# A change to a kernel

A Trainium2 kernel in Tile for eight cores. Each change is traced through the code before it is run; then its result is given, and at the end why.

## The inputs

From the reference program:

~~~python
kernel_name = 'mk_recurrent_d1_jaxref_r8_866521'
~~~

The reference program's inputs, by name, type and shape, before any split over the cores:

~~~text
L0_attn_x: bfloat16 [4, 1024, 128]
L0_attn_w_qkv: bfloat16 [384, 128]
L0_attn_b_qkv: bfloat16 [384]
L0_attn_w_lepe: bfloat16 [128, 1, 3]
L0_attn_b_lepe: bfloat16 [128]
L0_ffn_g_shared: bfloat16 [128]
L0_ffn_W1_s: bfloat16 [2, 128, 512]
L0_ffn_b1_s: bfloat16 [2, 512]
L0_ffn_W2_s: bfloat16 [2, 512, 128]
L0_ffn_b2_s: bfloat16 [2, 128]
L0_ffn_g_routed: bfloat16 [128]
L0_ffn_W1_r: bfloat16 [8, 128, 512]
L0_ffn_b1_r: bfloat16 [8, 512]
L0_ffn_W2_r: bfloat16 [8, 512, 128]
L0_ffn_b2_r: bfloat16 [8, 128]
L0_ffn_centroids: bfloat16 [128, 8]
~~~

## The kernel

This version passes the check below. Parts that the changes do not touch are left out, as marked.

~~~python
import numpy as np
import ml_dtypes
from contextlib import ExitStack
from concourse import bass, mybir
AF = mybir.ActivationFunctionType
ALU = mybir.AluOpType
AX = mybir.AxisListType
F32 = mybir.dt.float32
BF16 = mybir.dt.bfloat16
I32 = mybir.dt.int32
C = 128
NK = 8
NQ = 4
NH = 16
NG = 4
NR = 8
CAP = 64
SHIFT = 80.0
CAP_MAX = CAP + 0.5
RS_MAX = 2e31
AVW = 5
def input_shard_spec():
    return {"L0_attn_x": (("core_a", "core_b"), None, None)}
def _tables():
# ... lines 25 to 35 left out
        order = np.concatenate([tok + 512 * h, tok + 512 * (1 - h)], axis=1)
# ... lines 37 to 48 left out
    con = np.concatenate([np.eye(128), np.triu(np.ones((128, 128)), 1), np.tile(np.arange(1, CAP + 1), (128, 1))], axis=1)
    return out, ind, con.astype(ml_dtypes.bfloat16)
def kernel(tc, ins, outs):
# ... lines 52 to 58 left out
    def after(a, b):
        tc.add_manual_dep(a.ins, b.ins.name, mybir.DependencyInfo(mybir.DependencyClass.NoSync, mybir.DependencyReason.DATA), reason="order")
    def order(*insts):
        for a, b in zip(insts[1:], insts):
            after(a, b)
# ... lines 64 to 67 left out
    with es:
        P = es.enter_context(tc.sbuf_pool(name="const", bufs=1))
        W2 = es.enter_context(tc.sbuf_pool(name="work", bufs=2))
        PP = es.enter_context(tc.sbuf_pool(name="pp", bufs=6))
        PA = es.enter_context(tc.psum_pool(name="pa", bufs=1))
        es_ps = es.enter_context(ExitStack())
        PS = es_ps.enter_context(tc.psum_pool(name="ps", bufs=3))
        def sbank(shape, dt, name):
            return PS.tile(shape, dt, name=name, tag="s")
        def abank(shape, dt, name):
            return PA.tile(shape, dt, name=name, tag="a")
        def mbank(shape, dt, name):
            return PA.tile(shape, dt, name=name, tag="m")
        x_sb = P.tile([128, NK, C], BF16, name="x_sb")
        xf = x[0, :, :]
        nc.sync.dma_start(out=x_sb[:, 0:4, :], in_=xf[bass.ds(half * 512, 512), :].rearrange("(p t) c -> p t c", t=4))
        nc.sync.dma_start(out=x_sb[:, 4:8, :], in_=xf[bass.ds(oth * 512, 512), :].rearrange("(p t) c -> p t c", t=4))
        con = P.tile([128, 256 + CAP], BF16, name="con")
        nc.scalar.dma_start(out=con[:], in_=con_d[:, :])
        ident, tri, iota = con[:, 0:128], con[:, 128:256], con[:, 256:256 + CAP]
        wq_sb = P.tile([128, 3, C], BF16, name="wq_sb")
        nc.scalar.dma_start(out=wq_sb[:], in_=ins["L0_attn_w_qkv"][:, :].rearrange("(s p) c -> p s c", p=128))
        brow = P.tile([128, 256], BF16, name="brow")
        nc.vector.memset(brow[:], 0.0)
        nc.scalar.dma_start(out=brow[0:1, :], in_=ins["L0_attn_b_qkv"][0:256].unsqueeze(0))
        cent = P.tile([128, 8], BF16, name="cent")
        nc.scalar.dma_start(out=cent[:], in_=ins["L0_ffn_centroids"][:, :])
        vrow = P.tile([42, C], BF16, name="vrow")
        nc.scalar.dma_start(out=vrow[0:8, :], in_=ins["L0_ffn_b1_s"][:, :].rearrange("e (k h) -> (e k) h", h=128))
        nc.scalar.dma_start(out=vrow[40:41, :], in_=ins["L0_ffn_g_shared"][:].unsqueeze(0))
        nc.sync.dma_start(out=vrow[41:42, :], in_=ins["L0_ffn_g_routed"][:].unsqueeze(0))
        nc.sync.dma_start(out=vrow[8:40, :], in_=ins["L0_ffn_b1_r"][:, :].rearrange("e (k h) -> (e k) h", h=128))
        w1 = P.tile([128, 10, 512], BF16, name="w1")
        w2 = P.tile([128, 10, 4, C], BF16, name="w2")
        nc.sync.dma_start(out=w1[:, 0:2, :], in_=ins["L0_ffn_W1_s"][:, :, :].rearrange("e c h -> c e h"))
        tab = P.tile([128, 194], F32, name="tab")
        nc.sync.dma_start(out=tab[:], in_=tab_d[bass.ds(half, 1), :, :].rearrange("o p f -> (o p) f"))
        nc.sync.dma_start(out=w1[:, 2:6, :], in_=ins["L0_ffn_W1_r"][0:4, :, :].rearrange("e c h -> c e h"))
        nc.sync.dma_start(out=w1[:, 6:10, :], in_=ins["L0_ffn_W1_r"][4:8, :, :].rearrange("e c h -> c e h"))
        lrow = P.tile([128, 5], BF16, name="lrow")
        nc.sync.dma_start(out=lrow[:, 0:3], in_=ins["L0_attn_w_lepe"][:, 0, :])
        nc.sync.dma_start(out=lrow[:, 3:4], in_=ins["L0_attn_b_lepe"][:].unsqueeze(1))
        nc.sync.dma_start(out=lrow[:, 4:5], in_=ins["L0_attn_b_qkv"][256:384].unsqueeze(1))
        nc.sync.dma_start(out=w2[:, 0:2, :, :], in_=ins["L0_ffn_W2_s"][:, :, :].rearrange("e (k h) c -> h e k c", h=128))
        nc.sync.dma_start(out=w2[:, 2:10, :, :], in_=ins["L0_ffn_W2_r"][:, :, :].rearrange("e (k h) c -> h e k c", h=128))
        b2 = P.tile([128, C], BF16, name="b2")
        nc.gpsimd.memset(b2[:], 0.0)
        nc.sync.dma_start(out=b2[0:8, :], in_=ins["L0_ffn_b2_r"][:, :])
        nc.sync.dma_start(out=b2[8:10, :], in_=ins["L0_ffn_b2_s"][:, :])
        indt = P.tile([128, 512], BF16, name="indt")
        nc.gpsimd.memset(indt[:], 0.0)
        nc.sync.dma_start(out=indt[0:3, :], in_=ind_d[bass.ds(half, 1), :, :].rearrange("o p f -> (o p) f"))
        nc.scalar.preload_act_table_set("natural_log_exp_and_others")
        ones0 = P.tile([128, 128], BF16, name="ones0")
        nc.vector.memset(ones0[:], 0.0)
        nc.vector.memset(ones0[0:1, :], 1.0)
        ones = P.tile([128, 128], BF16, name="ones")
        nc.vector.memset(ones[:], 1.0)
        kaug = [P.tile([128, NK, 4, 32], BF16, name=f"kaug{g}") for g in range(NG)]
        qauga = P.tile([128, NG, NQ, 4, 32], BF16, name="qauga")
        qaug = [qauga[:, g, :, :, :] for g in range(NG)]
        kTa = P.tile([128, NG, NK, C], BF16, name="kTa")
        kT = [kTa[:, g, :, :] for g in range(NG)]
        qTa = P.tile([128, NG, 512], BF16, name="qTa")
        qT = [qTa[:, g, :] for g in range(NG)]
        sel = P.tile([128, NQ, NR, 128], BF16, name="sel")
        vaug = P.tile([128, NK, NH + AVW - 1, 9], BF16, name="vaug")
        gate = P.tile([128, NQ, 16], BF16, name="gate")
        gT = P.tile([128, NQ, C], BF16, name="gT")
        def zero(eng, ap):
            eng.memset(ap.bitcast(F32), 0.0)
# ... lines 139 to 150 left out
        def warm(n):
            for _ in range(n):
                nc.tensor.matmul(q_bank[:, 1, :, :], lhsT=ones[:], rhs=ones[:].unsqueeze(1).to_broadcast([128, 4, 128]), start=True, stop=True, skip_group_check=True)
# ... lines 154 to 157 left out
        xT = P.tile([128, NQ, C], BF16, name="xT")
# ... lines 159 to 162 left out
        wT = P.tile([128, 384], BF16, name="wT")
# ... lines 164 to 169 left out
        st = P.tile([128, NK, 6], F32, name="st")
        sa = P.tile([128, 12], F32, name="sa")
        sd = P.tile([128, NK], F32, name="sd")
        sv = P.tile([128, NK], F32, name="sv")
        lnv = P.tile([128, 12], F32, name="lnv")
        r = P.tile([128, 12], F32, name="r")
        nb = P.tile([128, 12], F32, name="nb")
        xn = P.tile([128, NK, C], BF16, name="xn")
        xr = P.tile([128, NQ, C], BF16, name="xr")
        xnT = P.tile([128, NK, C], BF16, name="xnT")
        xrS = P.tile([128, NQ, C], BF16, name="xrS")
# ... lines 181 to 190 left out
        nc.scalar.activation(lnv[:], lnv[:], AF.Ln)
        nc.scalar.activation(r[:], lnv[:], AF.Exp, scale=-0.5)
        nb_i = nc.vector.scalar_tensor_tensor(out=nb[:], in0=sa[:], scalar=-0.5, in1=r[:], op0=ALU.mult, op1=ALU.mult)
        for t in range(NK):
            if t == 4:
                nc.gpsimd.tensor_scalar(out=xn[:, t, :], in0=x_sb[:, t, :], scalar1=r[:, t:t + 1], scalar2=nb[:, t:t + 1], op0=ALU.mult, op1=ALU.add)
            elif t < 4:
                xn_i = nc.vector.tensor_scalar(out=xn[:, t, :], in0=x_sb[:, t, :], scalar1=r[:, t:t + 1], scalar2=nb[:, t:t + 1], op0=ALU.mult, op1=ALU.add)
            else:
                nc.scalar.activation(xn[:, t, :], x_sb[:, t, :], AF.Identity, bias=nb[:, t:t + 1], scale=r[:, t:t + 1])
        for t in range(NQ):
            xr_last = nc.gpsimd.tensor_scalar(out=xr[:, t, :], in0=x_sb[:, t, :], scalar1=r[:, 8 + t:9 + t], scalar2=nb[:, 8 + t:9 + t], op0=ALU.mult, op1=ALU.add)
        warm(4)
        vt_ps = mbank([128, 42], BF16, "vt_ps")
        nc.tensor.transpose(vt_ps[:], vrow[:], ident[0:42, 0:42])
        fcols = P.tile([128, 42], F32, name="fcols")
        fc_i = nc.vector.tensor_copy(fcols[:], vt_ps[:])
        lg = mbank([128, 5, 8], F32, "lg")
        for t in range(NQ):
            nc.tensor.matmul(lg[:, t, :], lhsT=xT[:, t, :], rhs=cent[:], start=True, stop=True)
        nc.tensor.matmul(lg[:, 4, :], lhsT=ones[:], rhs=cent[:], start=True, stop=True)
        xt_ps = [sbank([128, 4, C], BF16, "xt_ps"), abank([128, 4, C], BF16, "xt_ps1")]
        for t in range(NK):
            nc.tensor.transpose(xt_ps[t // 4][:, t % 4, :], xn[:, t, :], ident)
        warm(2)
        xnT_i = nc.vector.tensor_copy(xnT[:, 0:4, :], xt_ps[0][:])
        xnT_a = nc.scalar.copy(xnT[:, 4:8, :], xt_ps[1][:])
        k_mm = []
        for t in range(4):
            nc.tensor.matmul(q_ps[:, t, :], lhsT=xnT[:, t, :], rhs=wT[:, 0:128], start=False, stop=True, skip_group_check=True)
        for t in range(NK):
            k_mm.append(nc.tensor.matmul(k_ps[:, t, :], lhsT=xnT[:, t, :], rhs=wT[:, 128:256], start=False, stop=True, skip_group_check=True))
        phk = P.tile([128, NK, NH, 8], F32, name="phk")
        phq = P.tile([128, NQ, NH, 8], F32, name="phq")
        ek = P.tile([128, NK, C], F32, name="ek")
        eq = P.tile([128, NQ, C], F32, name="eq")
        exps = []
        exps.append(nc.scalar.activation(eq[:], q_ps, AF.Exp))
        exps.append(nc.scalar.activation(ek[:], k_ps[:], AF.Exp))
        lcs = P.tile([128, 8], F32, name="lcs")
        sg = P.tile([128, NQ, 8], F32, name="sg")
        m8 = P.tile([128, NQ, 8], F32, name="m8")
        ss = P.tile([128, NQ], F32, name="ss")
        lt = P.tile([128, NQ, 8], F32, name="lt")
        mask = P.tile([128, NQ, 8], BF16, name="mask")
        posm = P.tile([128, NQ, 8], BF16, name="posm")
        d = [nb_i, fc_i, xn_i]
        d.append(nc.vector.tensor_copy(lcs[:], lg[:, 4, :]))
        d.append(nc.vector.tensor_tensor(out=lt[:], in0=lcs[:].unsqueeze(1).to_broadcast([128, NQ, 8]), in1=nb[:, 0:4].unsqueeze(2).to_broadcast([128, NQ, 8]), op=ALU.mult))
        d.append(nc.vector.tensor_tensor(out=sg[:], in0=lg[:, 0:4, :], in1=r[:, 0:4].unsqueeze(2).to_broadcast([128, NQ, 8]), op=ALU.mult))
        d.append(xnT_i)
        d.append(nc.vector.tensor_tensor(out=sg[:], in0=sg[:], in1=lt[:], op=ALU.add))
        sg_i = nc.scalar.activation(sg[:], sg[:], AF.Exp, scale=-1.0)
        order(xnT_a, sg_i, *exps)
        d.append(nc.vector.tensor_scalar_add(sg[:], sg[:], 1.0))
        d.append(nc.vector.reciprocal(sg[:], sg[:]))
        for t in range(NQ):
            d.append(nc.vector.max(out=m8[:, t, :], in_=sg[:, t, :]))
        d.append(nc.vector.tensor_tensor(out=mask[:], in0=sg[:], in1=m8[:, :, 1:2].to_broadcast([128, NQ, 8]), op=ALU.is_ge))
        xr_ps = abank([128, NQ, C], BF16, "xr_ps")
        for t in range(NQ):
            nc.tensor.transpose(xr_ps[:, t, :], xr[:, t, :], ident)
        d.append(nc.vector.tensor_scalar(out=xrS[:], in0=xr_ps[:], scalar1=fcols[:, 40:41], scalar2=None, op0=ALU.mult))
        pos_ps = mbank([128, NQ, 8], F32, "pos_ps")
        pos_i = nc.tensor.matmul(pos_ps[:], lhsT=tri, rhs=mask[:], start=True, stop=True)
        warm(3)
        d.append(nc.vector.tensor_reduce(out=ss[:], in_=sg[:], axis=AX.X, op=ALU.add))
        d.append(nc.vector.reciprocal(ss[:], ss[:]))
        d.append(nc.vector.scalar_tensor_tensor(out=posm[:], in0=pos_ps[:], scalar=1.0, in1=mask[:], op0=ALU.add, op1=ALU.mult))
        def build_sel(o):
            return nc.vector.tensor_tensor(out=sel[:, o::2, :, CAP * o:CAP * o + CAP], in0=iota.unsqueeze(1).unsqueeze(1).to_broadcast([128, 2, NR, CAP]), in1=posm[:, o::2, :].unsqueeze(3).to_broadcast([128, 2, NR, CAP]), op=ALU.is_equal)
        nc.gpsimd.tensor_scalar_min(eq[:], eq[:], 1.0)
        nc.gpsimd.tensor_scalar_min(ek[:], ek[:], 1.0)
        d.append(nc.vector.scalar_tensor_tensor(out=phq[:].rearrange("p t h d -> p t (h d)"), in0=q_ps, scalar=1.0, in1=eq[:], op0=ALU.add, op1=ALU.max))
        d.append(build_sel(0))
        hts = [P.tile([128, 4, 512], BF16, name=f"ht{e}") for e in range(2)]
        htr = [P.tile([128, 4, 4 * CAP], BF16, name=f"htr{e}") for e in range(NR)]
        gelus = []
        def up_mm(e, cp):
            hp = sbank([128, 2, 512], F32, "hp")
            for j in range(2):
                c = 2 * cp + j
                nc.tensor.matmul(hp[:, j, :], lhsT=w1[:, e, 128 * c:128 * c + 128], rhs=xrS[:].rearrange("p t c -> p (t c)"), start=True, stop=True)
            return hp
        def up_act(e, cp, hp):
            for j in range(2):
                c = 2 * cp + j
                i = nc.scalar.activation(hts[e][:, c, :], hp[:, j, :], AF.Gelu, bias=fcols[:, 4 * e + c:4 * e + c + 1])
                if not gelus:
                    for x_ in exps:
                        after(i, x_)
                gelus.append(i)
        es_pe.close()
        es.enter_context(tc.manual_schedule(engines={mybir.EngineType.PE, mybir.EngineType.Activation}))
        xg = P.tile([128, NQ, NR, CAP], BF16, name="xg")
        def gather(t):
            o = CAP * (t % 2)
            xg_ps = (abank if t in (1, 2) else mbank)([128, NR, CAP], F32, "xg_ps")
            nc.tensor.matmul(xg_ps[:], lhsT=xr[:, t, :], rhs=sel[:, t, :, o:o + CAP], start=True, stop=True)
            if t == 2:
                nc.scalar.activation(xg[:, t, :, :], xg_ps[:], AF.Copy, scale=fcols[:, 41:42])
            else:
                d.append(nc.vector.tensor_scalar(out=xg[:, t, :, :], in0=xg_ps[:], scalar1=fcols[:, 41:42], scalar2=None, op0=ALU.mult))
        up_act(0, 0, up_mm(0, 0))
        up_act(0, 1, up_mm(0, 1))
        d.append(build_sel(1))
        hp = up_mm(1, 0)
        gather(2)
        gather(0)
        up_act(1, 0, hp)
        up_act(1, 1, up_mm(1, 1))
        gather(1)
        gather(3)
        d.append(nc.vector.tensor_tensor(out=sg[:], in0=sg[:], in1=mask[:], op=ALU.mult))
        d.append(nc.vector.tensor_tensor(out=gate[:, :, 0:8], in0=sg[:], in1=ss[:].unsqueeze(2).to_broadcast([128, NQ, 8]), op=ALU.mult))
        d.append(nc.vector.scalar_tensor_tensor(out=phk[:].rearrange("p t h d -> p t (h d)"), in0=k_ps[:], scalar=1.0, in1=ek[:], op0=ALU.add, op1=ALU.max))
        order(*d)
        def up_routed(e):
            hp = sbank([128, 4, 4 * CAP], F32, "hr")
            for b in range((1, 2, 2, 1, 0, 0, 0, 0)[e]):
                nc.tensor.matmul(hp[:, 2 * b:2 * b + 2, :], lhsT=ones[:], rhs=ones[:].unsqueeze(1).to_broadcast([128, 4, 128]), start=True, stop=True, skip_group_check=True)
            for c in range(4):
                nc.tensor.matmul(hp[:, c, :], lhsT=w1[:, 2 + e, 128 * c:128 * c + 128], rhs=xg[:, :, e, :], start=True, stop=True)
            for c in range(4):
                j = 8 + 4 * e + c
                gelus.append(nc.scalar.activation(htr[e][:, c, :], hp[:, c, :], AF.Gelu, bias=fcols[:, j:j + 1]))
        sqq = P.tile([128, NQ, NH, 8], F32, name="sqq")
        nq = P.tile([128, NQ, NH], F32, name="nq")
        nc.gpsimd.tensor_tensor(out=sqq[:], in0=phq[:], in1=phq[:], op=ALU.mult)
        for w in (4, 2):
            nc.gpsimd.tensor_tensor(out=sqq[:, :, :, 0:w], in0=sqq[:, :, :, 0:w], in1=sqq[:, :, :, w:2 * w], op=ALU.add)
        nc.gpsimd.tensor_tensor(out=nq[:], in0=sqq[:, :, :, 0], in1=sqq[:, :, :, 1], op=ALU.add)
        sqk = P.tile([128, NK, NH, 8], F32, name="sqk")
        nk = P.tile([128, NK, NH], F32, name="nk")
        mkb = P.tile([128, NH], BF16, name="mkb")
        n = [d[-1],
             nc.vector.tensor_tensor(out=sqk[:], in0=phk[:], in1=phk[:], op=ALU.mult),
             nc.vector.tensor_reduce(out=nk[:], in_=sqk[:], axis=AX.X, op=ALU.add),
             nc.vector.tensor_reduce(out=mkb[:], in_=nk[:].rearrange("p t h -> p h t"), axis=AX.X, op=ALU.max)]
        def norm_a():
            mk_ps = mbank([16, 128], BF16, "mk_ps")
            nc.tensor.transpose(mk_ps[:], mkb[:], ident)
            mkx = P.tile([16, 1], F32, name="mkx")
            i = nc.vector.tensor_reduce(out=mkx[:], in_=mk_ps[:], axis=AX.X, op=ALU.max)
            return [i, nc.vector.tensor_scalar(out=mkd[:], in0=ident[0:16, 0:16], scalar1=mkx[:], scalar2=1.01 / 8, op0=ALU.mult, op1=ALU.mult)]
        mkd = P.tile([16, 16], BF16, name="mkd")
        z = P.tile([128, NQ, NH], F32, name="z")
        y0 = P.tile([128, NQ, NH], F32, name="y0")
        yi = P.tile([128, NQ, NH], F32, name="yi")
        def norm_b():
            mb_ps = mbank([128, NH], F32, "mb_ps")
            nc.tensor.matmul(mb_ps[:], lhsT=ones[0:16, :], rhs=mkd[:], start=True, stop=True)
            return [nc.vector.tensor_tensor(out=z[:], in0=nq[:], in1=mb_ps[:].unsqueeze(1).to_broadcast([128, NQ, NH]), op=ALU.mult),
                    nc.vector.tensor_scalar(out=y0[:].bitcast(I32), in0=z[:].bitcast(I32), scalar1=0.5, scalar2=float(0x1FBD1DF5), op0=ALU.mult, op1=ALU.add),
                    nc.vector.reciprocal(yi[:], y0[:]),
                    nc.vector.tensor_tensor(out=yi[:], in0=yi[:], in1=z[:], op=ALU.mult),
                    nc.vector.tensor_tensor(out=y0[:], in0=y0[:], in1=yi[:], op=ALU.add)]
        def rope(ph, nt, tco, aug, is_q, g):
            src = ph[:, :, 4 * g:4 * g + 4, :]
            t1 = W2.tile([128, nt, 4, 8], F32, name=f"t1_{nt}")
            t2 = W2.tile([128, nt, 4, 8], F32, name=f"t2_{nt}")
            ct = tab[:, tco:tco + nt * 8].rearrange("p (t d) -> p t d", d=8).unsqueeze(2).to_broadcast([128, nt, 4, 8])
            so = tco + nt * 8
            stt = tab[:, so:so + nt * 8].rearrange("p (t d) -> p t d", d=8).unsqueeze(2).to_broadcast([128, nt, 4, 8])
            for par in range(2):
                i = nc.gpsimd.tensor_tensor(out=t2[:, :, :, par::2], in0=src[:, :, :, 1 - par::2], in1=stt[:, :, :, par::2], op=ALU.mult)
            ho = (0, 8) if is_q else (0, 16)
            lo = 16 if is_q else 8
# ... lines 359 to 364 left out
        def dve_k(g):
            return rope(phk, NK, 0, kaug[g], False, g)
        def dve_q(g):
            return rope(phq, NQ, 128, qaug[g], True, g)
        def dve_m(g):
            return nc.vector.tensor_scalar(out=qaug[g][:, :, :, 24], in0=y0[:, :, 4 * g:4 * g + 4], scalar1=-0.5, scalar2=SHIFT, op0=ALU.mult, op1=ALU.add)
        held = {}
        def bank_of(name, shape, dt, bank=mbank):
            if name not in held:
                held[name] = bank(shape, dt, name)
            return held[name]
        def pe_k(g, part, bank=mbank):
            ktp = bank_of(f"ktp{g}", [128, NK, C], BF16, bank)
            for t in range(4 * part, 4 * part + 4):
                nc.tensor.transpose(ktp[:, t, :], kaug[g][:, t, :, :].rearrange("p h d -> p (h d)"), ident)
            if part == 1:
                return nc.vector.tensor_copy(kT[g], ktp[:])
        def pe_q(g, bank=mbank):
            qtp = bank_of(f"qtp{g}", [128, NQ, C], BF16, bank)
            for t in range(NQ):
                nc.tensor.transpose(qtp[:, t, :], qaug[g][:, t, :, :].rearrange("p h d -> p (h d)"), ident)
            return nc.vector.tensor_copy(qT[g], qtp[:].rearrange("p t c -> p (t c)"))
        selT = P.tile([128, NQ, NR, 128], BF16, name="selT")
        def sel_trans(t, b):
            stp = bank_of(f"stp{t}", [128, NR, 128], BF16)
            for e in range(4 * b, 4 * b + 4):
                nc.tensor.transpose(stp[:, e, :], sel[:, t, e, :], ident)
            if b == 1:
                nc.vector.tensor_copy(selT[:, t, :, :], stp[:])
        yg = P.tile([128, NR, 2, C], BF16, name="yg")
        def down(e, tp, bank=mbank):
            y = bank_of(f"y{e // 2}", [128, 2, 2, C], F32, bank)
            for c in range(4):
                nc.tensor.matmul(y[:, e % 2, tp, :], lhsT=htr[e][:, c, 128 * tp:128 * tp + 128], rhs=w2[:, 2 + e, c, :], start=(c == 0), stop=(c == 3))
            if e % 2 == 1 and tp == 1:
                return nc.vector.tensor_copy(yg[:, e - 1:e + 1, :, :], y[:])
        def downs(e, bank):
            for i in (e, e + 1):
                for tp in range(2):
                    last = down(i, tp, bank)
            return last
        up_routed(0)
        up_routed(1)
        v_ps = sbank([128, NK, C], F32, "v_ps")
        for t in range(NK):
            nc.tensor.matmul(v_ps[:, t, :], lhsT=xnT[:, t, :], rhs=wT[:, 256:384], start=True, stop=True)
        def copy_v(b):
            return nc.vector.tensor_copy(vaug[:, 4 * b:4 * b + 4, 0:NH, 0:8], v_ps[:, 4 * b:4 * b + 4, :].rearrange("p t (h d) -> p t h d", d=8))
        vq, _ = dve_q(0)
        vk, _ = dve_k(0)
        up_routed(2)
        up_routed(3)
        na = norm_a()
        y_a = downs(0, abank)
        up_routed(4)
        nb_ = norm_b()
        up_routed(5)
        up_routed(6)
        up_routed(7)
        y_b = downs(2, mbank)
        pe_k(0, 0, abank)
        kt_i = pe_k(0, 1, abank)
        dm = [dve_m(g) for g in range(NG)]
        dve_mark = pe_q(0, abank)
        n += [copy_v(0), copy_v(1), *na, *vq, *vk, y_a, *nb_, dm[0], kt_i, dve_mark, y_b]
        order(*n)
        rest, _ = dve_k(1)
        after(rest[0], y_b)
        rest, pool_mark = dve_q(1)
        after(rest[0], y_b)
        xh = P.tile([128, NQ, C], F32, name="xh")
        wl = P.tile([128, 3, C], BF16, name="wl")
        vecT = P.tile([128, C], BF16, name="vecT")
        lep = P.tile([128, NQ, C], F32, name="lep")
        lepf = P.tile([128, NQ, C], F32, name="lepf")
        facc = P.tile([128, NQ, C], F32, name="facc")
        sh3 = P.tile([128, 2, C], BF16, name="sh3")
        def gate_sel():
            for o in range(2):
                part = sel[:, o::2, :, CAP * o:CAP * o + CAP]
                nc.gpsimd.tensor_tensor(out=part, in0=part, in1=gate[:, o::2, 0:8].unsqueeze(3).to_broadcast([128, 2, NR, CAP]), op=ALU.mult)
        def gates():
            gp = mbank([16, NQ, C], BF16, "gp")
            for t in range(NQ):
                nc.tensor.transpose(gp[:, t, :], gate[:, t, :], ident)
            nc.vector.tensor_copy(gT[0:16, :, :], gp[:])
            for t in range(NQ):
                i = nc.gpsimd.tensor_scalar(out=xh[:, t, :], in0=x_sb[:, t, :], scalar1=r[:, t:t + 1], scalar2=nb[:, t:t + 1], op0=ALU.mult, op1=ALU.add)
                after(i, pool_mark)
        def ffn_sum(t, part):
            fp = bank_of("fps", [128, NQ, C], F32)
            if part == 0:
                nc.tensor.matmul(fp[:, t, :], lhsT=gT[:, t, :], rhs=b2[:], start=True, stop=False)
            if part < 2:
                for c in range(4):
                    nc.tensor.matmul(fp[:, t, :], lhsT=hts[part][:, c, 128 * t:128 * t + 128], rhs=w2[:, part, c, :], start=False, stop=False)
            else:
                for e in range(4 * part - 8, 4 * part - 4):
                    nc.tensor.matmul(fp[:, t, :], lhsT=selT[:, t, e, :], rhs=yg[:, e, t // 2, :], start=False, stop=(e == NR - 1))
        def silu_a():
            nc.vector.tensor_tensor(out=facc[:], in0=held["fps"][:], in1=xh[:], op=ALU.add)
        def silu_b():
            sl = P.tile([128, NQ, C], F32, name="sl")
            nc.scalar.activation(sl[:], facc[:], AF.Tanh, scale=0.5)
            nc.vector.scalar_tensor_tensor(out=facc[:], in0=sl[:], scalar=1.0, in1=facc[:], op0=ALU.add, op1=ALU.mult)
            nc.vector.tensor_scalar(out=facc[:], in0=facc[:], scalar1=0.5, scalar2=None, op0=ALU.mult)
            nc.vector.tensor_tensor(out=lepf[:], in0=lep[:], in1=facc[:], op=ALU.mult)
            nc.vector.tensor_tensor(out=lepf[:], in0=lepf[:], in1=x_sb[:, 0:4, :], op=ALU.add)
        wlf = P.tile([128, 5], F32, name="wlf")
        wv = P.tile([128, 3, C], BF16, name="wv")
        vec = P.tile([128, C], BF16, name="vec")
        def lepe_w(last):
# ... lines 477 to 484 left out
            tmp = P.tile([128, 1], F32, name="ltmp")
# ... lines 486 to 492 left out
        def lepe_t():
            lp = mbank([128, 4, C], BF16, "lp")
            for d in range(3):
                nc.tensor.transpose(lp[:, d, :], wv[:, d, :], ident)
            nc.tensor.transpose(lp[:, 3, :], vec[:], ident)
            nc.vector.tensor_copy(wl[:], lp[:, 0:3, :])
            nc.vector.tensor_copy(vecT[:], lp[:, 3, :])
        def lepe(t):
            lps = bank_of("lps", [128, NQ, C], F32)
            left = sh3[:, 0, :] if t == 0 else xnT[:, t - 1, :]
            right = sh3[:, 1, :] if t == 3 else xnT[:, t + 1, :]
            nc.tensor.matmul(lps[:, t, :], lhsT=left, rhs=wl[:, 0, :], start=True, stop=False)
            nc.tensor.matmul(lps[:, t, :], lhsT=xnT[:, t, :], rhs=wl[:, 1, :], start=False, stop=False)
            nc.tensor.matmul(lps[:, t, :], lhsT=right, rhs=wl[:, 2, :], start=False, stop=False)
            nc.tensor.matmul(lps[:, t, :], lhsT=indt[:, 128 * t:128 * t + 128], rhs=vecT[:], start=False, stop=True)
            if t == 3:
                nc.vector.tensor_copy(lep[:], lps[:])
        def part(f, *a):
            return lambda: f(*a)
        def both(*fs):
            return lambda: [f() for f in fs]
        def rope_after(f, g, i):
            v, _ = f(g)
            after(v[0], i)
        marks = []
        def k_then():
            i = pe_k(1, 1)
            marks.append(i)
            rope_after(dve_k, 2, i)
        def q_then():
            i = pe_q(1)
            rope_after(dve_q, 2, i)
            rope_after(dve_k, 3, i)
        def warm_m():
            mb = mbank([128, 512], F32, "warm")
            nc.tensor.matmul(mb[:], lhsT=ones[:], rhs=ones[:].unsqueeze(1).to_broadcast([128, 4, 128]), start=True, stop=True)
        def many(fs):
            return lambda: [f() for f in fs]
        chunks = [[part(pe_k, 1, 0), k_then], [q_then], [gates, part(dve_q, 3)], [warm_m],
                  [part(pe_k, 2, 0), part(pe_k, 2, 1), gate_sel], [lambda: lepe_w(pe_q(2))], [warm_m],
                  [part(pe_k, 3, 0), part(pe_k, 3, 1)], [part(pe_q, 3)], [lepe_t]]
        chunks += [[part(sel_trans, t, 0), part(sel_trans, t, 1)] for t in range(NQ)]
        chunks += [[part(lepe, t), part(lepe, t + 1)] for t in (0, 2)]
        chunks += [[part(down, e, 0), part(down, e, 1)] for e in range(4, NR)]
        steps = [part(ffn_sum, t, q) for t in range(NQ) for q in range(4)]
        chunks += [steps[i:i + 2] for i in range(0, len(steps), 2)]
        chunks += [[silu_a], [silu_b]]
        chunks = [many(c) for c in chunks]
        ov = out[:, :, :].rearrange("b s c -> (b s) c").rearrange("(r p t) c -> p r t c", r=8, t=4)
        es_ps.close()
        PS = es.enter_context(tc.psum_pool(name="ps2", bufs=2))
        W = 3
        mines = [P.tile([128, 2 * C + 2], BF16, name=f"mine{ph}") for ph in range(2)]
        everys = [P.tile([128, 8, 2 * C + 2], BF16, name=f"every{ph}") for ph in range(2)]
        rss = P.tile([128, 2, NG, 2, 4], F32, name="rss")
        bad = P.tile([128, 4], F32, name="bad")
        atta = P.tile([128, 2, 2, NH, 8], F32, name="atta")
        atts = [atta[:, ph, :, :, :] for ph in range(2)]
        def combine(ph, c0, c1):
            tl, cs = slice(2 * ph, 2 * ph + 2), slice(c0, c1)
            af = atts[ph].rearrange("p t h d -> p t (h d)")[:, :, cs]
            nc.vector.tensor_tensor(out=af, in0=af, in1=facc[:, tl, cs], op=ALU.mult)
            nc.vector.tensor_tensor(out=mines[ph][:, 0:2 * C].rearrange("p (t c) -> p t c", c=C)[:, :, cs], in0=af, in1=lepf[:, tl, cs], op=ALU.add)
        def send(ph, *cuts):
            every = everys[ph]
            with tc.collective(replica_groups=[list(range(8))], shared_outs=[every[:]], sems=1) as cc:
                (recv,) = cc.sems
                for c0, c1 in cuts:
                    cc.remote_dma_broadcast_einops(every[:, :, c0:c1], mines[ph][:, c0:c1], remote_sem=recv, repeat="R p c -> S p R c")
                cc.wait_inc(recv, 16 * len(cuts), acquire=[every[:]])
        def store(ph):
            nc.sync.dma_start(out=ov[:, :, 2 * ph:2 * ph + 2, :], in_=everys[ph][:, :, 0:2 * C].rearrange("p r (t c) -> p r t c", c=C))
        banks = [(ph, g, kp, h) for ph in range(2) for g in range(NG) for kp in range(NK // 2) for h in range(4)]
        units = [banks[i:i + W] for i in range(0, len(banks), W)]
        sc, pr, avs = {}, {}, {}
        ready = []
        GB = 2 * NK
        def qk(u):
            sc[u] = sbank([128, W, 2, 256], F32, "s")
            for j in range(2):
                for i, (ph, g, kp, h) in enumerate(units[u]):
                    hs = slice(32 * h, 32 * h + 32)
                    nc.tensor.matmul(sc[u][:, i, j, :], lhsT=kT[g][hs, 2 * kp + j, :], rhs=qT[g][hs, 256 * ph:256 * ph + 256], start=True, stop=True, tile_position=(32 * h, 0))
        def expo(u):
            n = len(units[u])
            pr[u] = PP.tile([128, W, 2, 256], BF16, name="p")
            i = nc.scalar.activation(pr[u][:, 0:n, :, :], sc[u][:, 0:n, :, :], AF.Exp)
            if u == 0:
                for x_ in gelus:
                    after(i, x_)
        def rescale(ph, g, done):
# ... lines 584 to 591 left out
            w = W2.tile([128, 2, 4, 8], F32, name="w")
# ... lines 593 to 599 left out
        def early_flags():
            i = nc.vector.tensor_reduce(out=bad[:, 1:2], in_=posm[:].rearrange("p t e -> p (t e)"), axis=AX.X, op=ALU.max)
            after(i, marks[0])
            nc.vector.tensor_reduce(out=bad[:, 2:3], in_=rss[:].rearrange("p a g t h -> p (a g t h)")[:, 0:8 * (2 * NG - 1)], axis=AX.X, op=ALU.max)
            nc.vector.tensor_scalar(out=bad[:, 2:3], in0=bad[:, 2:3], scalar1=RS_MAX, scalar2=None, op0=ALU.is_ge)
            nc.vector.tensor_scalar(out=bad[:, 1:2], in0=bad[:, 1:2], scalar1=CAP_MAX, scalar2=bad[:, 2:3], op0=ALU.is_gt, op1=ALU.max)
        def side(u):
            if u < len(chunks):
                chunks[u]()
            else:
                warm_m()
            if u + 1 == len(chunks):
                combine(0, 0, C)
                send(0, (0, 2 * C))
                store(0)
                combine(1, 0, 32 * len(ready))
        todo = []
        def values(u):
# ... lines 618 to 637 left out
            if u + 1 < len(units):
                side(u)
        avs[0, 0] = abank([128, 2, 4, AVW, 9], F32, "av")
        qk(0)
        qk(1)
        for _ in range(8):
            nc.tensor.matmul(avs[0, 0][:].rearrange("p t h a d -> p (t h a d)")[:, 0:256], lhsT=ones[:], rhs=ones[:].unsqueeze(1).to_broadcast([128, 2, 128]), start=True, stop=True, skip_group_check=True)
        for u in range(len(units)):
            expo(u)
# ... lines 647 to 652 left out
        store(1)
        fl_ps = mbank([1, 8], F32, "fl_ps")
        nc.tensor.matmul(fl_ps[:], lhsT=ones[:, 0:1], rhs=everys[1][:, :, 2 * C], start=True, stop=True)
        fli = P.tile([1, 1], F32, name="fli")
        nc.vector.tensor_reduce(out=fli[:], in_=fl_ps[:], axis=AX.X, op=ALU.add)
        redo = nc.values_load(fli[0:1, 0:1].bitcast(I32), min_val=0, max_val=0x7F800000)
        with tc.If(redo > 0, preferred_fallthrough_block=False):
            one = bass.ds
            xrR = P.tile([128, NQ, C], BF16, name="xrR")
            xr2_ps = abank([128, NQ, C], BF16, "xr2_ps")
            for t in range(NQ):
                nc.tensor.transpose(xr2_ps[:, t, :], xr[:, t, :], ident)
            nc.vector.tensor_scalar(out=xrR[:], in0=xr2_ps[:], scalar1=fcols[:, 41:42], scalar2=None, op0=ALU.mult)
            with tc.For_i(0, NQ, 1) as t:
                f2 = mbank([128, C], F32, "f2")
                nc.tensor.matmul(f2[:], lhsT=gT[:, one(t, 1), :].rearrange("p a c -> p (a c)"), rhs=b2[:], start=True, stop=False)
                for e in range(2):
                    for c in range(4):
                        nc.tensor.matmul(f2[:], lhsT=hts[e][:, c, one(128 * t, 128)], rhs=w2[:, e, c, :], start=False, stop=(e == 1 and c == 3))
                nc.vector.tensor_tensor(out=facc[:, one(t, 1), :], in0=f2[:].unsqueeze(1), in1=xh[:, one(t, 1), :], op=ALU.add)
            with tc.For_i(0, NR, 1) as e:
                hd = W2.tile([128, 4, 512], BF16, name="hd")
                for c in range(4):
                    hp = sbank([128, 512], F32, "hp")
                    nc.tensor.matmul(hp[:], lhsT=w1[:, one(2 + e, 1), 128 * c:128 * c + 128].rearrange("p a c -> p (a c)"), rhs=xrR[:].rearrange("p t c -> p (t c)"), start=True, stop=True)
                    nc.scalar.activation(hd[:, c, :], hp[:], AF.Gelu, bias=fcols[:, one(8 + 4 * e + c, 1)])
                yd = mbank([128, NQ, C], F32, "yd")
                for t in range(NQ):
                    for c in range(4):
                        nc.tensor.matmul(yd[:, t, :], lhsT=hd[:, c, 128 * t:128 * t + 128], rhs=w2[:, one(2 + e, 1), c, :].rearrange("p a c -> p (a c)"), start=(c == 0), stop=(c == 3))
                yw = W2.tile([128, NQ, C], F32, name="yw")
                nc.vector.tensor_tensor(out=yw[:], in0=yd[:], in1=gate[:, :, one(e, 1)].to_broadcast([128, NQ, C]), op=ALU.mult)
                nc.vector.tensor_tensor(out=facc[:], in0=facc[:], in1=yw[:], op=ALU.add)
            silu_b()
            mx = P.tile([128, NQ, 4], F32, name="mx")
            acc = P.tile([128, 2, 4, 9], F32, name="acc")
            qz = P.tile([128, 4, 512], BF16, name="qz")
            nc.vector.memset(qz[:], 0.0)
            def q_again(g):
                qtp = abank([128, NQ, C], BF16, "qtp_r")
                for t in range(NQ):
                    nc.tensor.transpose(qtp[:, t, :], qauga[:, one(g, 1), t, :, :].rearrange("p a h d -> p (a h d)"), ident)
                for h in range(4):
                    hs = slice(32 * h, 32 * h + 32)
                    nc.vector.tensor_copy(qz[hs, h, :], qtp[hs, :, :].rearrange("p t c -> p (t c)"))
            with tc.For_i(0, NG, 1) as g:
                nc.vector.memset(qauga[:, one(g, 1), :, :, 24:25], 0.0)
                q_again(g)
                with tc.For_i(0, NQ, 1) as t:
                    for h in range(4):
                        s_ps = sbank([128, 2, 512], F32, "s_ps")
                        for b in range(2):
                            nc.tensor.matmul(s_ps[:, b, :], lhsT=qz[:, h, one(128 * t, 128)], rhs=kTa[:, one(g, 1), 4 * b:4 * b + 4, :].rearrange("p a t c -> p (a t c)"), start=True, stop=True)
                        nc.vector.tensor_reduce(out=mx[:, one(t, 1), h:h + 1].rearrange("p a h -> p (a h)"), in_=s_ps[:], axis=AX.XY, op=ALU.max)
                nc.vector.tensor_scalar(out=qauga[:, one(g, 1), :, :, 24].rearrange("p a t h -> p (a t) h"), in0=mx[:], scalar1=-1.0, scalar2=None, op0=ALU.mult)
                q_again(g)
                with tc.For_i(0, 2, 1) as ph:
                    nc.vector.memset(acc[:], 0.0)
                    with tc.For_i(0, NK, 1) as kc:
                        av = abank([128, 2, 4, 9], F32, "av_r")
                        for h in range(4):
                            s_ps = sbank([128, 256], F32, "s_r")
                            nc.tensor.matmul(s_ps[:], lhsT=kTa[:, one(g, 1), one(kc, 1), :].rearrange("p a t c -> p (a t c)"), rhs=qz[:, h, one(256 * ph, 256)], start=True, stop=True)
                            p = PP.tile([128, 256], BF16, name="p_r")
# ... lines 717 to 720 left out
                    rs = W2.tile([128, 2, 4], F32, name="rs")
# ... lines 722 to 729 left out
~~~

## The check

Each version is built for the chip and then run in the instruction-level simulator with its race detector on. The run must end, and the outputs must be finite and agree with the reference within bounds. A version can fail by a data race, a semaphore race, a deadlock, NaN or inf, wrong values, a read of memory that it has not written, or a refusal by the build. The simulator fills memory that was never written with NaN and refuses most reads of bytes that still belong to an earlier tile. Tile gives a tile its slot at its first write; tiles of one tag take their slots in the order in which the code first writes them, while other ready work may be reordered; a deadlock over slots is found when the kernel is built.

## Change 1, to the kernel above

~~~diff
--- before.py
+++ after.py
@@ -92,16 +92,18 @@
         nc.scalar.dma_start(out=brow[0:1, :], in_=ins["L0_attn_b_qkv"][0:256].unsqueeze(0))
         cent = P.tile([128, 8], BF16, name="cent")
         nc.scalar.dma_start(out=cent[:], in_=ins["L0_ffn_centroids"][:, :])
-        vrow = P.tile([42, C], BF16, name="vrow")
+        vrow = P.tile([10, C], BF16, name="vrow")
         nc.scalar.dma_start(out=vrow[0:8, :], in_=ins["L0_ffn_b1_s"][:, :].rearrange("e (k h) -> (e k) h", h=128))
-        nc.scalar.dma_start(out=vrow[40:41, :], in_=ins["L0_ffn_g_shared"][:].unsqueeze(0))
-        nc.sync.dma_start(out=vrow[41:42, :], in_=ins["L0_ffn_g_routed"][:].unsqueeze(0))
-        nc.sync.dma_start(out=vrow[8:40, :], in_=ins["L0_ffn_b1_r"][:, :].rearrange("e (k h) -> (e k) h", h=128))
+        nc.scalar.dma_start(out=vrow[8:9, :], in_=ins["L0_ffn_g_shared"][:].unsqueeze(0))
+        nc.sync.dma_start(out=vrow[9:10, :], in_=ins["L0_ffn_g_routed"][:].unsqueeze(0))
         w1 = P.tile([128, 10, 512], BF16, name="w1")
         w2 = P.tile([128, 10, 4, C], BF16, name="w2")
         nc.sync.dma_start(out=w1[:, 0:2, :], in_=ins["L0_ffn_W1_s"][:, :, :].rearrange("e c h -> c e h"))
         tab = P.tile([128, 194], F32, name="tab")
         nc.sync.dma_start(out=tab[:], in_=tab_d[bass.ds(half, 1), :, :].rearrange("o p f -> (o p) f"))
+        b1r = P.tile([128, 512], BF16, name="b1r")
+        for g in range(4):
+            nc.sync.dma_start(out=b1r[32 * g:32 * g + 8, :], in_=ins["L0_ffn_b1_r"][:, :])
         nc.sync.dma_start(out=w1[:, 2:6, :], in_=ins["L0_ffn_W1_r"][0:4, :, :].rearrange("e c h -> c e h"))
         nc.sync.dma_start(out=w1[:, 6:10, :], in_=ins["L0_ffn_W1_r"][4:8, :, :].rearrange("e c h -> c e h"))
         lrow = P.tile([128, 5], BF16, name="lrow")
@@ -201,9 +203,9 @@
         for t in range(NQ):
             xr_last = nc.gpsimd.tensor_scalar(out=xr[:, t, :], in0=x_sb[:, t, :], scalar1=r[:, 8 + t:9 + t], scalar2=nb[:, 8 + t:9 + t], op0=ALU.mult, op1=ALU.add)
         warm(4)
-        vt_ps = mbank([128, 42], BF16, "vt_ps")
-        nc.tensor.transpose(vt_ps[:], vrow[:], ident[0:42, 0:42])
-        fcols = P.tile([128, 42], F32, name="fcols")
+        vt_ps = mbank([128, 10], BF16, "vt_ps")
+        nc.tensor.transpose(vt_ps[:], vrow[:], ident[0:10, 0:10])
+        fcols = P.tile([128, 10], F32, name="fcols")
         fc_i = nc.vector.tensor_copy(fcols[:], vt_ps[:])
         lg = mbank([128, 5, 8], F32, "lg")
         for t in range(NQ):
@@ -250,7 +252,7 @@
         xr_ps = abank([128, NQ, C], BF16, "xr_ps")
         for t in range(NQ):
             nc.tensor.transpose(xr_ps[:, t, :], xr[:, t, :], ident)
-        d.append(nc.vector.tensor_scalar(out=xrS[:], in0=xr_ps[:], scalar1=fcols[:, 40:41], scalar2=None, op0=ALU.mult))
+        d.append(nc.vector.tensor_scalar(out=xrS[:], in0=xr_ps[:], scalar1=fcols[:, 8:9], scalar2=None, op0=ALU.mult))
         pos_ps = mbank([128, NQ, 8], F32, "pos_ps")
         pos_i = nc.tensor.matmul(pos_ps[:], lhsT=tri, rhs=mask[:], start=True, stop=True)
         warm(3)
@@ -288,9 +290,9 @@
             xg_ps = (abank if t in (1, 2) else mbank)([128, NR, CAP], F32, "xg_ps")
             nc.tensor.matmul(xg_ps[:], lhsT=xr[:, t, :], rhs=sel[:, t, :, o:o + CAP], start=True, stop=True)
             if t == 2:
-                nc.scalar.activation(xg[:, t, :, :], xg_ps[:], AF.Copy, scale=fcols[:, 41:42])
+                nc.scalar.activation(xg[:, t, :, :], xg_ps[:], AF.Copy, scale=fcols[:, 9:10])
             else:
-                d.append(nc.vector.tensor_scalar(out=xg[:, t, :, :], in0=xg_ps[:], scalar1=fcols[:, 41:42], scalar2=None, op0=ALU.mult))
+                d.append(nc.vector.tensor_scalar(out=xg[:, t, :, :], in0=xg_ps[:], scalar1=fcols[:, 9:10], scalar2=None, op0=ALU.mult))
         up_act(0, 0, up_mm(0, 0))
         up_act(0, 1, up_mm(0, 1))
         d.append(build_sel(1))
@@ -307,13 +309,12 @@
         order(*d)
         def up_routed(e):
             hp = sbank([128, 4, 4 * CAP], F32, "hr")
-            for b in range((1, 2, 2, 1, 0, 0, 0, 0)[e]):
-                nc.tensor.matmul(hp[:, 2 * b:2 * b + 2, :], lhsT=ones[:], rhs=ones[:].unsqueeze(1).to_broadcast([128, 4, 128]), start=True, stop=True, skip_group_check=True)
             for c in range(4):
-                nc.tensor.matmul(hp[:, c, :], lhsT=w1[:, 2 + e, 128 * c:128 * c + 128], rhs=xg[:, :, e, :], start=True, stop=True)
+                rs = slice(32 * c, 32 * c + 8)
+                nc.tensor.matmul(hp[:, c, :], lhsT=b1r[rs, 128 * c:128 * c + 128], rhs=ident[rs, 32 * c + e:32 * c + e + 1].to_broadcast([8, 4 * CAP]), start=True, stop=False, tile_position=(32 * c, 0), skip_group_check=True)
             for c in range(4):
-                j = 8 + 4 * e + c
-                gelus.append(nc.scalar.activation(htr[e][:, c, :], hp[:, c, :], AF.Gelu, bias=fcols[:, j:j + 1]))
+                nc.tensor.matmul(hp[:, c, :], lhsT=w1[:, 2 + e, 128 * c:128 * c + 128], rhs=xg[:, :, e, :], start=False, stop=True, skip_group_check=True)
+            gelus.append(nc.scalar.activation(htr[e][:], hp[:], AF.Gelu))
         sqq = P.tile([128, NQ, NH, 8], F32, name="sqq")
         nq = P.tile([128, NQ, NH], F32, name="nq")
         nc.gpsimd.tensor_tensor(out=sqq[:], in0=phq[:], in1=phq[:], op=ALU.mult)
@@ -323,9 +324,10 @@
         sqk = P.tile([128, NK, NH, 8], F32, name="sqk")
         nk = P.tile([128, NK, NH], F32, name="nk")
         mkb = P.tile([128, NH], BF16, name="mkb")
-        n = [d[-1],
-             nc.vector.tensor_tensor(out=sqk[:], in0=phk[:], in1=phk[:], op=ALU.mult),
-             nc.vector.tensor_reduce(out=nk[:], in_=sqk[:], axis=AX.X, op=ALU.add),
+        up_routed(0)
+        nc.scalar.activation(sqk[:], phk[:], AF.Square)
+        up_routed(1)
+        nks = [nc.vector.tensor_reduce(out=nk[:], in_=sqk[:], axis=AX.X, op=ALU.add),
              nc.vector.tensor_reduce(out=mkb[:], in_=nk[:].rearrange("p t h -> p h t"), axis=AX.X, op=ALU.max)]
         def norm_a():
             mk_ps = mbank([16, 128], BF16, "mk_ps")
@@ -398,13 +400,6 @@
                 nc.tensor.matmul(y[:, e % 2, tp, :], lhsT=htr[e][:, c, 128 * tp:128 * tp + 128], rhs=w2[:, 2 + e, c, :], start=(c == 0), stop=(c == 3))
             if e % 2 == 1 and tp == 1:
                 return nc.vector.tensor_copy(yg[:, e - 1:e + 1, :, :], y[:])
-        def downs(e, bank):
-            for i in (e, e + 1):
-                for tp in range(2):
-                    last = down(i, tp, bank)
-            return last
-        up_routed(0)
-        up_routed(1)
         v_ps = sbank([128, NK, C], F32, "v_ps")
         for t in range(NK):
             nc.tensor.matmul(v_ps[:, t, :], lhsT=xnT[:, t, :], rhs=wT[:, 256:384], start=True, stop=True)
@@ -415,23 +410,20 @@
         up_routed(2)
         up_routed(3)
         na = norm_a()
-        y_a = downs(0, abank)
         up_routed(4)
+        up_routed(5)
         nb_ = norm_b()
-        up_routed(5)
         up_routed(6)
         up_routed(7)
-        y_b = downs(2, mbank)
         pe_k(0, 0, abank)
         kt_i = pe_k(0, 1, abank)
         dm = [dve_m(g) for g in range(NG)]
-        dve_mark = pe_q(0, abank)
-        n += [copy_v(0), copy_v(1), *na, *vq, *vk, y_a, *nb_, dm[0], kt_i, dve_mark, y_b]
-        order(*n)
+        dve_mark = pe_q(0)
+        order(d[-1], *vq, *nks, copy_v(0), *na, *vk, copy_v(1), *nb_, dm[0], kt_i, dve_mark)
         rest, _ = dve_k(1)
-        after(rest[0], y_b)
+        after(rest[0], dve_mark)
         rest, pool_mark = dve_q(1)
-        after(rest[0], y_b)
+        after(rest[0], dve_mark)
         xh = P.tile([128, NQ, C], F32, name="xh")
         wl = P.tile([128, 3, C], BF16, name="wl")
         vecT = P.tile([128, C], BF16, name="vecT")
@@ -442,7 +434,8 @@
         def gate_sel():
             for o in range(2):
                 part = sel[:, o::2, :, CAP * o:CAP * o + CAP]
-                nc.gpsimd.tensor_tensor(out=part, in0=part, in1=gate[:, o::2, 0:8].unsqueeze(3).to_broadcast([128, 2, NR, CAP]), op=ALU.mult)
+                i = nc.gpsimd.tensor_tensor(out=part, in0=part, in1=gate[:, o::2, 0:8].unsqueeze(3).to_broadcast([128, 2, NR, CAP]), op=ALU.mult)
+                after(i, pool_mark)
         def gates():
             gp = mbank([16, NQ, C], BF16, "gp")
             for t in range(NQ):
@@ -533,7 +526,7 @@
                   [part(pe_k, 3, 0), part(pe_k, 3, 1)], [part(pe_q, 3)], [lepe_t]]
         chunks += [[part(sel_trans, t, 0), part(sel_trans, t, 1)] for t in range(NQ)]
         chunks += [[part(lepe, t), part(lepe, t + 1)] for t in (0, 2)]
-        chunks += [[part(down, e, 0), part(down, e, 1)] for e in range(4, NR)]
+        chunks += [[part(down, e, 0), part(down, e, 1)] for e in range(NR)]
         steps = [part(ffn_sum, t, q) for t in range(NQ) for q in range(4)]
         chunks += [steps[i:i + 2] for i in range(0, len(steps), 2)]
         chunks += [[silu_a], [silu_b]]
@@ -662,7 +655,7 @@
             xr2_ps = abank([128, NQ, C], BF16, "xr2_ps")
             for t in range(NQ):
                 nc.tensor.transpose(xr2_ps[:, t, :], xr[:, t, :], ident)
-            nc.vector.tensor_scalar(out=xrR[:], in0=xr2_ps[:], scalar1=fcols[:, 41:42], scalar2=None, op0=ALU.mult)
+            nc.vector.tensor_scalar(out=xrR[:], in0=xr2_ps[:], scalar1=fcols[:, 9:10], scalar2=None, op0=ALU.mult)
             with tc.For_i(0, NQ, 1) as t:
                 f2 = mbank([128, C], F32, "f2")
                 nc.tensor.matmul(f2[:], lhsT=gT[:, one(t, 1), :].rearrange("p a c -> p (a c)"), rhs=b2[:], start=True, stop=False)
@@ -670,12 +663,17 @@
                     for c in range(4):
                         nc.tensor.matmul(f2[:], lhsT=hts[e][:, c, one(128 * t, 128)], rhs=w2[:, e, c, :], start=False, stop=(e == 1 and c == 3))
                 nc.vector.tensor_tensor(out=facc[:, one(t, 1), :], in0=f2[:].unsqueeze(1), in1=xh[:, one(t, 1), :], op=ALU.add)
+            bc_ps = abank([128, 4, 8], BF16, "bc_ps")
+            for c in range(4):
+                nc.tensor.transpose(bc_ps[:, c, :], b1r[0:8, 128 * c:128 * c + 128], ident[0:8, 0:8])
+            bcol = P.tile([128, 4, 8], F32, name="bcol")
+            nc.vector.tensor_copy(bcol[:], bc_ps[:])
             with tc.For_i(0, NR, 1) as e:
                 hd = W2.tile([128, 4, 512], BF16, name="hd")
                 for c in range(4):
                     hp = sbank([128, 512], F32, "hp")
                     nc.tensor.matmul(hp[:], lhsT=w1[:, one(2 + e, 1), 128 * c:128 * c + 128].rearrange("p a c -> p (a c)"), rhs=xrR[:].rearrange("p t c -> p (t c)"), start=True, stop=True)
-                    nc.scalar.activation(hd[:, c, :], hp[:], AF.Gelu, bias=fcols[:, one(8 + 4 * e + c, 1)])
+                    nc.scalar.activation(hd[:, c, :], hp[:], AF.Gelu, bias=bcol[:, c, one(e, 1)])
                 yd = mbank([128, NQ, C], F32, "yd")
                 for t in range(NQ):
                     for c in range(4):
~~~

### Trace

1. Hunks in order.
 - `vrow` shrinks from 42 to 10 rows: b1_s in 0-7, g_shared in 8, g_routed in 9.
 - `b1r` [128, 512] BF16 is new; four DMAs write rows 32g to 32g+7.
 - `vt_ps` and `fcols` shrink to 10 columns; scale columns move from 40/41 to 8/9.
 - `up_routed` drops its warm matmuls, adds four K=8 bias matmuls with `tile_position=(32 * c, 0)`, makes the weight matmuls `start=False`, and issues one Gelu over `hp[:]`.
 - `sqk` moves to a ScalarE Square between `up_routed(0)` and `up_routed(1)`.
 - `downs` goes; all eight experts are handled in `chunks`.
 - `pe_q(0)` moves to tag "m"; the DVE order list and the `after` marks change.
 - `gate_sel` is ordered after `pool_mark`.
 - The redo block gains `bc_ps` and `bcol`.

2. Is every row of `vrow` written? Rows 0:8, 8:9 and 9:10 cover all ten. The transpose uses `ident[0:10, 0:10]` into [128, 10]. Remaining `fcols` readers use `4 * e + c` with e in 0..1, so at most column 7, plus 8 and 9. No printed reader keeps an old index, so this closes.

3. Does anything read an unwritten row of `b1r`? `rs = slice(32 * c, 32 * c + 8)` gives 0-7, 32-39, 64-71 and 96-103, exactly the rows loaded. The redo block reads `b1r[0:8, ...]`. Both operands of each bias matmul start at 32c, matching the row tile. The moving operand `ident[rs, 32 * c + e : ...]` holds a single 1 at partition 32c+e, so the product is b1_r[e, 128c + m] in each of 256 columns. The algebra is right.

4. Which banks does `hp` occupy? [128, 4, 256] F32 is 4096 bytes per partition, two banks. c=0 takes columns 0-255 of the first bank and c=1 columns 256-511; c=2 and c=3 split the second bank likewise.

5. What happens to the written-bits across the two loops? Bias c=0 has `start=True`: it clears the bits of the first bank, writes columns 0-255 and sets their bits. Bias c=1 also has `start=True`, into the same bank and all four quadrants. The Trainium skill's PSUM page states that such a matmul clears the bits of the whole 2 KiB bank on the quadrants it writes, not only its own columns, while leaving data in place. So the bits of columns 0-255 go clear and those of 256-511 become set. c=2 and c=3 repeat this in the second bank.

6. The second loop then runs with `start=False`. For c=0 the bits are clear, so W1 x overwrites the bias. For c=1 the bits are set, so it adds. c=2 overwrites and c=3 adds. Could c=0's weight matmul come before c=1's bias? PE is under `manual_schedule`, and the code completes the bias loop first; matmuls complete in issue order. Thus hidden chunks 0 and 2 of every expert, half of the 512 units, lose b1_r. `skip_group_check=True` only removes a check; it preserves no bits.

7. Is the pattern the same as other accumulations here? `ffn_sum`, `lepe` and `down` each finish one column range before the next `start=True` in that bank, so no open sum is cleared there. `up_routed` opens two groups in one bank at once, a different case.

8. Are the bias matmuls also a bank conflict? c=0 in row tile 0 and c=1 in row tile 32 write the same bank back to back. The skill's PSUM page says different row tiles must not access one bank at once. `qk` gives each index i its own bank and row tile, so it avoids this; the new loop does not. Queue order is the only order between the two. Whether the simulator reports this between two TensorE writes is not settled by the printed lines, so this is possible rather than certain.

9. Do the slots of tag "s" form a cycle? PE order is hr0, hr1, v_ps, hr2, hr3, mk_ps, hr4, hr5, mb_ps, hr6, hr7. With three slots, hr4 may wait on v_ps, released by `copy_v(1)`, which follows `na` and `vk`. `na` needs only the mk_ps transpose, already ahead of hr4. `nb_` comes after `copy_v(1)` and blocks no earlier PE work. ScalarE's Square waits on `phk`, whose producers precede it. No cycle.

10. Tags "m" and "a": qtp0 follows mb_ps in "m" and is released by its copy before ktp1; ktp0 leaves "a" before `avs[0, 0]` is written. Each `y` pair occupies two consecutive chunks with no other "m" tile first written between them.

11. Does the longer chunk list fit? It counts 10 + 4 + 2 + 8 + 8 + 2 = 34, against 43 units (128 banks by 3). `combine(0, 0, C)` runs at u=33, after phase 0 ends in unit 21. What follows in `values` is left out, so the cuts after that cannot be traced.

12. The single Gelu reads 1024 fp32 across two banks, within ScalarE's PSUM extent. `sqk` is written by ScalarE before the reduction into `nk`, a dependency Tile tracks. `bcol[:, c, one(e, 1)]` is [128, 1], and `bcol` is written before the loop.

13. Weighing: the loss of half the routed biases follows on every schedule from step 5, and it yields finite values, because PSUM holds valid products. Its size depends on the drawn b1_r; zero or tiny biases would hide it. The row-tile conflict is possible and would be met at the same instructions. The forecast is wrong values, with a reported bank conflict as the second candidate.

Verdict before the run: it gives wrong values (chance of passing: 17 in 100).

### Result

The version failed with a data race.

~~~text
concourse.bass_interp.WorkerRaceCondition: Worker process crashed during simulation: 1 (exit code 1), 2 (exit code 1), 3 (exit code 1), 4 (exit code 1), 5 (exit code 1), 6 (exit code 1), 7 (exit code 1), 8 (exit code 1)
Worker 1 raised bass_rust.PsumBankConflict: PSUM bank conflict (core 0): PE WRITE(hr_392) and the earlier PE WRITE(hr_392) both use PSUM bank 4, partitions 0-31, and nothing orders them: the earlier instruction is PE instruction #138 and engine PE is only synchronized with PE instructions through #128. PSUM collision: two Tensor Engine matmuls from different row tiles (stationary operands at SBUF partitions 0 and 32, tiling mode 32x128) write the same PSUM bank quadrant (partitions 0-127 and 0-127) without ordering. The PE array runs different row tiles of one tiling mode concurrently; on trn2 [cut]
Prior Instruction I-393 :  PE Matmult wait:S[Activation_88]>=18 out=[dt.float32@hr_392_set:[[1024, 128], [1, 256]]] in=[dt.bfloat16@con_114_set:[[320, 8], [0, 256]], dt.bfloat16@b1r_132_set:[[512, 8], [1, 128]]] start_tensor_calc=True stop_tensor_calc=False tile_size=(32, 128) tile_position=(0, 0) ldweights=False  layer=timed_kernel
Current Instruction I-394 :  PE Matmult out=[dt.float32@hr_392_set+256:[[1024, 128], [1, 256]]] in=[dt.bfloat16@con_114_set+10272:[[320, 8], [0, 256]], dt.bfloat16@b1r_132_set+16512:[[512, 8], [1, 128]]] start_tensor_calc=True stop_tensor_calc=False tile_size=(32, 128) tile_position=(32, 0) ldweights=False  layer=timed_kernel
Prior Instruction Traceback:
File "kernel.py", line 327, in kernel
up_routed(0)
File "kernel.py", line 314, in up_routed
nc.tensor.matmul(hp[:, c, :], lhsT=b1r[rs, 128 * c:128 * c + 128], rhs=ident[rs, 32 * c + e:32 * c + e + 1].to_broadcast([8, 4 * CAP]), start=True, stop=False, tile_position=(32 * c, 0), skip_group_check=True)
Current Instruction Trace
~~~

## Trying a fix

Step 8 found it: I-393 and I-394 are `up_routed(0)`'s bias matmuls c=0 and c=1, row tiles 0 and 32, both on `hr_392`, bank 4; the message is cut after "on trn2". Steps 5 and 6 add the lost bits. Each bank needs one row tile and one `start=True`.

~~~diff
--- before.py
+++ after.py
@@ -103,5 +103,5 @@
         nc.sync.dma_start(out=tab[:], in_=tab_d[bass.ds(half, 1), :, :].rearrange("o p f -> (o p) f"))
         b1r = P.tile([128, 512], BF16, name="b1r")
-        for g in range(4):
+        for g in range(2):
             nc.sync.dma_start(out=b1r[32 * g:32 * g + 8, :], in_=ins["L0_ffn_b1_r"][:, :])
         nc.sync.dma_start(out=w1[:, 2:6, :], in_=ins["L0_ffn_W1_r"][0:4, :, :].rearrange("e c h -> c e h"))
@@ -311,6 +311,7 @@
             hp = sbank([128, 4, 4 * CAP], F32, "hr")
             for c in range(4):
-                rs = slice(32 * c, 32 * c + 8)
-                nc.tensor.matmul(hp[:, c, :], lhsT=b1r[rs, 128 * c:128 * c + 128], rhs=ident[rs, 32 * c + e:32 * c + e + 1].to_broadcast([8, 4 * CAP]), start=True, stop=False, tile_position=(32 * c, 0), skip_group_check=True)
+                ro = 32 * (c // 2)
+                rs = slice(ro, ro + 8)
+                nc.tensor.matmul(hp[:, c, :], lhsT=b1r[rs, 128 * c:128 * c + 128], rhs=ident[rs, ro + e:ro + e + 1].to_broadcast([8, 4 * CAP]), start=(c % 2 == 0), stop=False, tile_position=(ro, 0), skip_group_check=True)
             for c in range(4):
                 nc.tensor.matmul(hp[:, c, :], lhsT=w1[:, 2 + e, 128 * c:128 * c + 128], rhs=xg[:, :, e, :], start=False, stop=True, skip_group_check=True)
~~~

Chunks 0 and 1 use row tile 0 in the first bank, chunks 2 and 3 row tile 32 in the second. The odd chunk's bias finds clear bits, overwrites its own columns and leaves its neighbour's bits set, so all four weight matmuls add. Remaining risks are the change from a 32-row tile to the full array in one bank, and the left-out tail of `values` with its longer chunk list. A pass is likelier than not. Chance of passing: 77 in 100.

The patched version passed the check.

The pass confirms that the race is gone and the values agree; it does not test the `start=` change alone, and the patched version was not run on a chip. The patch cures the fault, giving up four row tiles for two. "Each bank needs one row tile and one `start=True`" overstates both halves: two row tiles could share a bank if a wait ordered their writes, and two starts would also do if each chunk's weight matmul directly followed its bias matmul. No other printed line needs mending.

## Why change 1 failed

The Trainium skill's PSUM page gives the deciding rule: matmuls on different row tiles may not write one bank at once, and software must order them. Queue order does not. Before the change, `up_routed` passed each bias through the activation's `bias=` operand, and every matmul into `hp` used all 128 rows of the array.

The second fault has its own rule: a `start=True` clears the written-bits of the whole bank on the quadrants it writes, so no other sum in that bank on those quadrants may still be waiting for an addition.

A chip would be harmed: the skill's PSUM page reports error 1004 at four or more fp32 columns per matmul for this pairing, and these have 256.

The trace in hindsight. Step 8 found the exact pair, then closed it with "Whether the simulator reports this between two TensorE writes is not settled", and step 13 ranked it second. The PSUM page it cited says software must synchronize row tiles, and the check counts races as failures. With both bias matmuls back to back on PE and no wait between them, the conflict needed no unlucky schedule. It stops the run before any output is compared, so the wrong values that step 13 forecast are never reached.

Steps 5 and 6 describe a real second fault. The failing run stopped before its effect could appear. The patched version lacks it, since chunks 1 and 3 use `start=False`.

Step 11's counts hold: with W=3 the 64 phase-0 banks end inside unit 21, and 128 banks give 43 units. Step 9's order of `na` before the release of `v_ps` agrees with the `order` call.

To carry over. When matmuls are placed on several row tiles, compute each output's bank in bytes and check that no bank is written on the same quadrant from two row tiles of one tiling mode with only queue order between them. A second `start=True` on a bank and quadrant where another sum is still open is a separate fault.
